# A change to a kernel

A Trainium2 kernel in raw Bass. Each change is traced through the code before it is run; then its result is given, and at the end why.

## The inputs

The reference program's inputs, by name, type and shape:

~~~text
x: float32 [50000, 128]
src: int32 [12500]
dst: int32 [12500]
edge_attr_128: float32 [12500, 128]
edge_attr_20: float32 [12500, 20]
edge_weight: float32 [12500]
L0_gnn_bn_weight: float32 [128]
L0_gnn_bn_bias: float32 [128]
L0_gnn_bn_mean: float32 [128]
L0_gnn_bn_var: float32 [128]
L0_gnn_t: float32 []
L0_gnn_W1: float32 [128, 256]
L0_gnn_b1: float32 [256]
L0_gnn_ln_weight: float32 [256]
L0_gnn_ln_bias: float32 [256]
L0_gnn_W2: float32 [256, 128]
L0_gnn_b2: float32 [128]
L1_gnn_w1: float32 [128, 128]
L1_gnn_b1: float32 [128]
L1_gnn_w2: float32 [128, 128]
L1_gnn_b2: float32 [128]
L1_gnn_gamma: float32 [128]
L1_gnn_beta: float32 [128]
L2_gnn_W_in2f: float32 [128, 128]
L2_gnn_W_f1: float32 [20, 128]
L2_gnn_b_f1: float32 [128]
L2_gnn_W_f2: float32 [128, 128]
L2_gnn_b_f2: float32 [128]
L2_gnn_W_o1: float32 [128, 128]
L2_gnn_b_o1: float32 [128]
L2_gnn_W_o2: float32 [128, 128]
L2_gnn_b_o2: float32 [128]
L3_gnn_W1l: float32 [128, 128]
L3_gnn_b1l: float32 [128]
L3_gnn_W1r: float32 [128, 128]
L3_gnn_W2l: float32 [128, 128]
L3_gnn_b2l: float32 [128]
L3_gnn_W2r: float32 [128, 128]
~~~

## The kernel

This version passes the check below. Parts that the changes do not touch are left out, as marked.

~~~python
import concourse.bass as bass
import numpy as np
from concourse import mybir
from contextlib import ExitStack
F32, BF16, I32 = mybir.dt.float32, mybir.dt.bfloat16, mybir.dt.int32
ALU, ACT, AX = mybir.AluOpType, mybir.ActivationFunctionType, mybir.AxisListType
N, E, D, RBF = 50000, 12500, 128, 20
P, R = 125, 4
G = P * R
NG, EG = N // G, E // G
SPLIT = 112
U = 4
EPS = 1e-5
NOWHERE = 100000
# ... lines 15 to 25 left out
class At:
    def __init__(self, k, c):
        self.k, self.c = k, c
        self.slot = c % U
# ... lines 30 to 37 left out
def wait(eng, sem, at, per=1, late=0, base=0):
# ... lines 39 to 43 left out
def wait_slot(eng, sems, at, per=16, late=0):
# ... lines 45 to 58 left out
def rows(table, at, base=0):
    ap = table[bass.ds(at.n * G + base, G), :] if not at.fixed() else table[at.n * G + base:at.n * G + base + G, :]
# ... lines 61 to 67 left out
    def sem(self, name):
        self.taken.append(self.nc.alloc_semaphore(name=name))
        return self.taken[-1]
# ... lines 71 to 76 left out
def sem_list(K, name, n=U):
    return [K.sem(f"{name}{i}") for i in range(n)]
def setup(nc, K, I):
    def keep(name, shape, dt=F32):
        return K.ctx.enter_context(nc.sbuf_tensor(name, shape, dt))
    def sem(name):
        return K.sem(name)
    K.ident = keep("ident", [128, 128])
    K.eps, K.one, K.tiny = keep("eps", [128, 1]), keep("one", [128, 1]), keep("tiny", [128, 1])
    K.bn_sum, K.fold, K.bs, K.bo = keep("bn_sum", [128, 2]), keep("fold", [128, 8]), keep("bs", [128, 1]), keep("bo", [128, 1])
    K.last = keep("last", [P, EG, R])
    K.spc, K.alone = keep("spc", [128, 128]), keep("alone", [128, 128])
    K.ones3 = keep("ones3", [128, 128], BF16)
    K.ones_all = K.ones3
    K.col = {n: i for i, n in enumerate(COLS)}
    K.cols = keep("cols", [128, len(COLS)])
    K.mats = keep("mats", [128, 1920])
    K.W1c, K.W2 = K.mats[:, 0:256], K.mats[:, 256:512].rearrange("p (h n) -> p h n", h=2)
    K.wi = {n: i for i, n in enumerate(WEIGHTS)}
    K.bo2_rows = K.mats[:, 1792:1920]
    K.wf1 = keep("wf1", [RBF, 128])
    K.bias, K.bias_y = keep("bias", [128, 384], BF16), keep("bias_y", [128, 512], BF16)
    K.bias_s, K.bias_u = keep("bias_s", [128, 512], BF16), keep("bias_u", [128, 512], BF16)
    K.twice, K.cm = keep("twice", [128, 128]), keep("cm", [128, 128])
    K.same = keep("same", [128, E + 1], BF16)
    K.half, K.ob = keep("half", [128, 1]), keep("ob", [128, 1])
# ... lines 103 to 109 stand in the diff
        def tmp(name, shape, dt=F32):
            return ctx.enter_context(nc.sbuf_tensor(name, shape, dt))
        rows_ = tmp("brows", [128, 384])
        part = [tmp(f"bpart{i}", [128, 384], BF16) for i in range(3)]
        rest = [tmp(f"brest{i}", [128, 384]) for i in range(2)]
        mean, mean2 = tmp("mean_w", [128, 2]), tmp("mean_w2", [128, 4])
        fl, fl2 = tmp("fl", [P, EG, R]), tmp("fl2", [P, EG, R])
        doubled, centred = sem("doubled"), sem("centred")
        cols_in, mats_in, rows_in, idx_in, f1_in = sem("cols_in"), sem("mats_in"), sem("rows_in"), sem("idx_in"), sem("f1_in")
        consts, made, sq, split, wide, slots = sem("consts"), sem("made"), sem("sq"), sem("split"), sem("wide"), sem("slots")
        with nc.Block() as block:
# ... lines 121 to 147 left out
            def _(pool):
# ... lines 149 to 153 left out
                nc.gpsimd.iota(K.slot[:, :, :], pattern=[[G, EG], [1, R]], base=N, channel_multiplier=R).then_inc(slots, 1)
# ... lines 155 to 157 left out
            def _(dve):
                chain = [0]
                def link(ins):
                    chain[0] += 1
                    ins.then_inc(made, 1)
                    dve.wait_ge(made, chain[0])
# ... lines 164 to 166 left out
                for a, b in ((0, 256), (256, 384)):
                    link(nc.vector.reduce_sum(mean[:, 0:1], rows_[:, a:b], AX.X))
# ... lines 169 to 186 left out
                link(nc.vector.reduce_sum(mean[:, 0:1], K.W1c, AX.X))
                link(nc.vector.tensor_scalar(mean[:, 1:2], mean[:, 0:1], 1.0 / 256, None, ALU.mult))
                link(nc.vector.tensor_scalar(K.W1c, K.W1c, mean[:, 1:2], None, ALU.subtract))
                link(nc.vector.reduce_sum(mean2[:, 0:2], K.W2, AX.X))
                link(nc.vector.tensor_scalar(mean2[:, 2:4], mean2[:, 0:2], 1.0 / 128, None, ALU.mult))
                for h in range(2):
                    link(nc.vector.tensor_scalar(K.W2[:, h, :], K.W2[:, h, :], mean2[:, 2 + h:3 + h], None, ALU.subtract))
                dve.wait_ge(sq, 2)
                link(nc.vector.tensor_tensor(K.c("s0"), K.c("tmp"), K.c("bn_weight"), ALU.mult))
                link(nc.vector.tensor_tensor(K.c("o0"), K.c("s0"), K.c("bn_mean"), ALU.mult))
                link(nc.vector.tensor_tensor(K.c("o0"), K.c("bn_bias"), K.c("o0"), ALU.subtract))
                dve.wait_ge(centred, 1)
# ... lines 199 to 204 stand in the diff
                link(nc.vector.tensor_scalar(fl2[:, :, :], fl[:, :, :], float(NOWHERE), None, ALU.mult))
                link(nc.vector.tensor_tensor(K.to_d[:, :, :], K.dst, fl2[:, :, :], ALU.add))
def scatter_rows(nc, pool, table, idx, data, sem, limit):
    for g in range(EG):
        for r in range(R):
            pool.indirect_dma_start(out=table, out_offset=bass.IndirectOffsetOnAxis(ap=idx[:, g, r:r + 1], axis=0),
                                    in_=data(g, r), in_offset=None, bounds_check=limit,
                                    oob_is_err=False).then_inc(sem, 16)
def gather_rows(nc, pool, data, table, idx, sem, before=lambda g: None):
    for g in range(EG):
        before(g)
        for r in range(R):
            pool.indirect_dma_start(out=data(g, r), out_offset=None, in_=table,
                                    in_offset=bass.IndirectOffsetOnAxis(ap=idx[:, g, r:r + 1], axis=0)).then_inc(sem(g), 16)
# ... lines 219 to 224 left out
def past(eng, sem, t, per=1):
    if t >= 0:
        eng.wait_ge(sem, (t + 1) * per)
# ... lines 228 to 242 left out
class Deferred:
    def __init__(self, nc, K, ctx):
        self.nc, self.K, self.count = nc, K, 0
        self.made, self.rows_in = K.sem("df_made"), K.sem("df_rows")
        self.rows, self.rest = [ctx.enter_context(nc.sbuf_tensor(f"df_{n}", [128, 2 * D], F32)) for n in ("rows", "rest")]
        self.part = [ctx.enter_context(nc.sbuf_tensor(f"df_part{i}", [128, 2 * D], BF16)) for i in range(3)]
        self.mean = ctx.enter_context(nc.sbuf_tensor("df_mean", [128, 2], F32))
    def load(self, sp):
        sp.dma_start(self.rows[:, :], self.K.I["brows"][:, 384:640]).then_inc(self.rows_in, 16)
    def link(self, dve, ins):
        self.count += 1
        ins.then_inc(self.made, 1)
        dve.wait_ge(self.made, self.count)
    def centre(self, dve, block):
        nc, mean = self.nc, self.mean
        self.link(dve, nc.vector.reduce_sum(mean[:, 0:1], block, AX.X))
        self.link(dve, nc.vector.tensor_scalar(mean[:, 1:2], mean[:, 0:1], 1.0 / 128, None, ALU.mult))
        self.link(dve, nc.vector.tensor_scalar(block, block, mean[:, 1:2], None, ALU.subtract))
    def on_vector(self, dve, n):
        nc, K, rows, rest, part = self.nc, self.K, self.rows, self.rest, self.part
# ... lines 263 to 268 left out
        elif n == 2:
            dve.wait_ge(self.rows_in, 16)
            self.centre(dve, rows[:, 0:D])
            self.centre(dve, rows[:, D:2 * D])
            self.link(dve, nc.vector.tensor_scalar(K.cm[:, :], K.ident[:, :], 1.0, -1.0 / 128, ALU.mult, ALU.add))
        elif n == 3:
            self.link(dve, nc.vector.tensor_copy(part[0][:, :], rows[:, :]))
            self.link(dve, nc.vector.tensor_tensor(rest[:, :], rows[:, :], part[0][:, :], ALU.subtract))
            self.link(dve, nc.vector.tensor_copy(part[1][:, :], rest[:, :]))
            self.link(dve, nc.vector.tensor_tensor(rows[:, :], rest[:, :], part[1][:, :], ALU.subtract))
            self.link(dve, nc.vector.tensor_copy(part[2][:, :], rows[:, :]))
# ... lines 280 to 286 left out
def gen_all(nc, K, out):
    ctx = ExitStack()
    def sb(n, shape, dt=F32, k=2):
        return [ctx.enter_context(nc.sbuf_tensor(f"g_{n}{i}", shape, dt)) for i in range(k)]
    def sem(n):
        return K.sem(f"g_{n}")
# ... lines 293 to 297 left out
    NX = 8
# ... lines 299 to 304 left out
    with ctx:
        X = sb("x", [128, G], k=NX)
# ... lines 307 to 311 left out
        node = sb("node", [P, N // P], I32, k=1)[0]
        pen = sb("pen", [128, E], BF16, k=1)[0]
        dT = sb("dT", [128, CH + 1], I32)
        XS, XD, AT = sb("xs", [P, R, D], k=3), sb("xd", [P, R, D], k=3), sb("at", [128, G], k=3)
# ... lines 316 to 323 left out
        xsT, hn, xdT, xdc, m2, ms, lg, mx0, mx, c1, d1, d2, ex, me, den, num, lden, inv, ag, ha, same, pens = [sem(n) for n in (
            "xsT", "hn", "xdT", "xdc", "m2", "ms", "lg", "mx0", "mx", "c1", "d1", "d2", "ex", "me", "den", "num", "lden", "inv",
            "ag", "ha", "same", "pens")]
        df = Deferred(nc, K, ctx)
        shifted = sem("shifted")
        noded, map_init, map_set, map_got = [sem(n) for n in ("noded", "map_init", "map_set", "map_got")]
        with nc.Block() as block:
            @block.gpsimd
            def _(pool):
                nc.gpsimd.iota(node[:, :], pattern=[[1, N // P]], base=0, channel_multiplier=N // P).then_inc(noded, 1)
                for g in range(EG):
                    past(pool, xsT, g - 3)
                    for r in range(R):
                        pool.indirect_dma_start(out=XS[g % 3][:, r, :], out_offset=None, in_=K.I["x"],
                                                in_offset=bass.IndirectOffsetOnAxis(ap=K.src[:, g, r:r + 1], axis=0)).then_inc(xs_in[g % 3], 16)
                    past(pool, xdT, g - 3)
                    for r in range(R):
                        pool.indirect_dma_start(out=XD[g % 3][:, r, :], out_offset=None, in_=K.I["x"],
                                                in_offset=bass.IndirectOffsetOnAxis(ap=K.dst[:, g, r:r + 1], axis=0)).then_inc(xd_in[g % 3], 16)
# ... lines 343 to 346 left out
                    for h in range(2 * g, min(2 * g + 2, EG)):
                        for r in range(R):
                            pool.indirect_dma_start(out=K.M, out_offset=bass.IndirectOffsetOnAxis(ap=K.to_d[:, h, r:r + 1], axis=0),
                                                    in_=K.slot[:, h, r:r + 1], in_offset=None, bounds_check=N - 1,
                                                    oob_is_err=False).then_inc(map_set, 16)
                    for h in range(max(0, 2 * g - 26), EG if g == EG - 1 else max(0, 2 * g - 24)):
                        for r in range(R):
                            pool.indirect_dma_start(out=K.from_[:, h, r:r + 1], out_offset=None, in_=K.M,
                                                    in_offset=bass.IndirectOffsetOnAxis(ap=K.src[:, h, r:r + 1], axis=0)).then_inc(map_got, 16)
                pool.wait_ge(map_got, 16 * EG * R)
            @block.sync
            def _(sp):
                def load(q, t):
                    past(sp, o, q - NX)
                    sp.dma_start(X[q % NX][:, :], K.I["xT"][128 * t:128 * t + 128, :]).then_inc(x_in[q % NX], 16)
# ... lines 362 to 364 left out
                def store(q):
                    kind, t = seq[q]
                    base = G * t + (N if kind == "edge" else 0)
# ... lines 368 to 370 left out
                def clear(q):
                    kind, t = seq[q]
                    move(sp, slots_of(K.acc, t, N if kind == "edge" else 0), zero[:, :], cleared)
# ... lines 374 to 383 left out
                df.load(sp)
# ... lines 385 to 389 left out
                move(sp, slots_of(K.acc, EG, N), zero[:, :], cleared)
# ... lines 391 to 395 left out
            def _(pe):
                def first(q, b):
# ... lines 398 to 415 left out
                def second(q):
                    past(pe, x1, q - 2)
                    for j in range(R):
                        nc.tensor.matmul(pO[q % 2][0:P, D * j:D * j + D], X[q % NX][:, P * j:P * j + P], K.twice[:, :], start=j == 0, stop=False)
# ... lines 420 to 431 left out
                def turn_xd(q, g):
                    past_slot(pe, xd_in, g, 64)
                    bank_free(("xd", g))
                    for j in range(R):
                        m = nc.tensor.transpose(pE[:, P * j:P * j + P], XD[g % 3][:, j, :], K.ident[0:P, 0:P])
                    m.then_inc(xdT, 1)
                uses = []
                walk(seq, [(-1, "edge", lambda q, g: uses.append(("xd", g))), (-8, "edge", lambda q, g: uses.append(("xs", g)))])
# ... lines 440 to 444 left out
                walk(seq, [(1, "all", lambda q: first(q, 0)), (-1, "edge", turn_xd), (1, "all", lambda q: first(q, 1)), (2, "all", turn_z),
                           (3, "all", second), (-8, "edge", turn_xs)])
            @block.scalar
            def _(act):
                def hidden(q):
# ... lines 450 to 455 left out
                    nc.scalar.activation(HT[q % 2][:, :], X[q % NX][:, :], ACT.Relu, bias=K.ob[:, :], scale=K.c("s0")).then_inc(hid, 1)
# ... lines 457 to 492 left out
                def own(q, g):
                    past(act, xdT, g)
                    past(act, o, q - NX)
                    nc.scalar.activation(X[q % NX][:, :], pE[:, 0:G], ACT.Identity, bias=K.half[:, :]).then_inc(xdc, 1)
# ... lines 497 to 515 left out
            def _(dve):
                def reduce(q):
                    past(dve, sq, 2 * q + 1)
                    past(dve, ls, q - 2)
                    nc.vector.reduce_sum(SS[q % 2][:, :], SQ[q % 2][:, :, :], AX.X).then_inc(red, 1)
# ... lines 521 to 526 left out
                def reduce_o(q):
                    past(dve, sqo, q)
                    past(dve, lo, q - 2)
                    nc.vector.reduce_sum(SO[q % 2][:, :], SQO[q % 2][:, :, :], AX.X).then_inc(so, 1)
# ... lines 531 to 535 left out
                def shift(q, t):
                    dve.wait_ge(x_in[q % NX], landed[q])
                    nc.vector.tensor_scalar(X[q % NX][:, :], X[q % NX][:, :], K.half[:, :], None, ALU.add).then_inc(shifted, 1)
# ... lines 539 to 605 left out
                walk(seq, [(0, "all", lambda q: df.on_vector(dve, q)), (-5, "edge", maximum), (1, "all", reduce), (-4, "edge", fall), (4, "all", reduce_o), (-1, "edge", share),
# ... lines 607 to 609 left out
class Prepared:
    def __init__(self, nc, K, bank, ctx):
        self.nc, self.K, self.bank = nc, K, bank
        self.made, self.told = K.sem("pr_made"), K.sem("pr_told")
        self.count = 0
    def link(self, dve, ins):
        self.count += 1
        ins.then_inc(self.made, 1)
        dve.wait_ge(self.made, self.count)
    def on_tensor(self, pe, n):
        nc, K, bank = self.nc, self.K, self.bank
# ... lines 621 to 627 left out
        nc, K, bank = self.nc, self.K, self.bank
# ... lines 629 to 637 left out
def gin(nc, K):
# ... lines 639 to 647 left out
    ctx = ExitStack()
    with ctx:
        def sb(n, shape, dt=F32, k=2):
            return [ctx.enter_context(nc.sbuf_tensor(f"gin_{n}{i}", shape, dt)) for i in range(k)]
        def sem(n):
            return K.sem(f"gin_{n}")
        X, HR = sb("x", [P, 2 * R, D], k=4), sb("hr", [P, 2 * R, D], k=3)
        XE, HE, XS = sb("xe", [P, R, D]), sb("he", [P, R, D]), sb("xs", [P, R, D], k=4)
        XT, UT, SUM = sb("xT", [128, G]), sb("uT", [128, G]), sb("sum", [128, G])
        SU = sb("su", [128, NQ], k=1)[0]
        QR, ACC, QD = sb("qr", [P, R * D]), sb("acc", [P, R * D]), sb("qd", [P, D], k=1)[0]
        map_, mask, neg = sb("map", [NG, G], I32, k=1)[0], sb("mask", [128, G], BF16, k=1)[0], sb("neg", [128, 128], BF16, k=1)[0]
        now, before = sb("now", [EG, G], I32, k=1)[0], sb("before", [EG, G], I32, k=1)[0]
# ... lines 661 to 663 left out
        xin, ein, got, kept, stored, stored_e = [sem_list(K, f"gin_{n}", k) for n, k in (
            ("xin", 4), ("ein", 2), ("got", 4), ("kept", 4), ("stored", 3), ("stored_e", 2))]
        xT, xs, sT, scan, u, ut, sq, acc, zeroed, hp, hr, masked, small_in, placed, made, turned, inv, totals = [sem(n) for n in (
            "xT", "xs", "sT", "scan", "u", "ut", "sq", "acc", "zeroed", "hp", "hr", "masked", "small_in", "placed", "made", "turned", "inv", "totals")]
        pr = Prepared(nc, K, pR[2], ctx)
        def rows_of(q):
            kind, t = seq[q]
            return X[t // 2 % 4][:, t % 2 * R:t % 2 * R + R, :] if kind == "node" else XE[t % 2][:, :, :]
# ... lines 672 to 674 left out
        with nc.Block() as block:
            @block.gpsimd
            def _(pool):
                nc.gpsimd.iota(place[:, :], pattern=[[1, G]], base=1, channel_multiplier=G,
                               allow_small_or_imprecise_dtypes=True).then_inc(placed, 1)
                for g in range(EG):
                    past(pool, sT, g - 4)
                    past_slot(pool, kept, g - 4, 32)
                    for r in range(R):
                        pool.indirect_dma_start(out=XS[g % 4][:, r, :], out_offset=None, in_=K.x1,
                                                in_offset=bass.IndirectOffsetOnAxis(ap=K.from_[:, g, r:r + 1], axis=0)).then_inc(got[g % 4], 16)
            @block.sync
            def _(sp):
                def load(q):
                    kind, t = seq[q]
                    if kind == "node":
                        if t % 2 == 0:
                            if t >= 8:
                                past(sp, xT, node_at[t - 7])
                            move(sp, halves(X[t // 2 % 4]), pair_of(K.x1, t // 2), xin[t // 2 % 4])
                    else:
                        if t >= 2:
                            past(sp, xT, dst_at[t - 2])
                        move(sp, flat(XE[t % 2]), slots_of(K.x1, t, N), ein[t % 2])
                def keep(q):
                    kind, g = seq[q]
                    if kind == "dst":
                        past_slot(sp, got, g, 16 * R)
                        move(sp, slots_of(K.xs1, g), flat(XS[g % 4]), kept[g % 4])
                def store(q):
                    kind, t = seq[q]
                    past(sp, hr, q)
                    if kind == "dst":
                        move(sp, slots_of(K.h, t, N), flat(HE[t % 2]), stored_e[t % 2])
# ... lines 709 to 713 left out
                for i in range(-6, NQ + 4):
                    if 0 <= i + 6 < NQ:
                        load(i + 6)
                    if 0 <= i < NQ:
                        keep(i)
# ... lines 719 to 731 left out
            def _(pe):
                def turn_s(q):
                    kind, g = seq[q]
                    if kind == "dst":
                        past_slot(pe, got, g, 16 * R)
# ... lines 737 to 751 left out
                def first(q):
# ... lines 753 to 776 left out
                for i in range(NQ + 2):
# ... lines 778 to 785 left out
                    if 0 <= i - 1 < NQ:
                        first(i - 1)
# ... lines 788 to 792 left out
            def _(act):
# ... lines 794 to 798 left out
                def square(q):
                    past(act, hp, q)
                    past(act, acc, q - 2)
# ... lines 802 to 813 left out
            def _(dve):
# ... lines 815 to 830 left out
                def add(q):
                    past(dve, sq, q)
                    past(dve, acc, q - 2)
                    past(dve, zeroed, 1)
                    nc.vector.tensor_tensor(ACC[q % 2][:, :], ACC[q % 2][:, :], QR[q % 2][:, :], ALU.add).then_inc(acc, 1)
                chain = [0]
                def link(ins):
                    chain[0] += 1
                    ins.then_inc(made, 1)
                    dve.wait_ge(made, chain[0])
# ... lines 841 to 865 left out
                nc.vector.tensor_scalar(mask[0:NG, :].rearrange("t (r p) -> t r p", r=R), map_[:, :].rearrange("t (p r) -> t r p", r=R),
                                        N - 0.5, None, ALU.is_gt).then_inc(masked, 1)
# ... lines 868 to 879 left out
                nc.vector.reduce_sum(K.bn_sum[:, 0:1], SU[:, :], AX.X).then_inc(totals, 1)
                past(dve, acc, NQ - 1)
                nc.vector.tensor_tensor(ACC[0][:, :], ACC[0][:, :], ACC[1][:, :], ALU.add).then_inc(totals, 1)
                past(dve, totals, 1)
                nc.vector.reduce_sum(QD[:, :], ACC[0][:, :].rearrange("p (r d) -> p d r", r=R), AX.X).then_inc(totals, 1)
# ... lines 885 to 887 left out
class Fold:
    def __init__(self, nc, K, pm, pa):
        self.nc, self.K, self.pm, self.pa = nc, K, pm, pa
        self.made, self.sq, self.e, self.ln, self.pc, self.hm = [K.sem(f"bn_{n}") for n in ("made", "sq", "e", "ln", "pc", "hm")]
        self.c = [K.fold[:, i:i + 1] for i in range(8)]
    def on_vector(self, dve):
        nc, K, c, n = self.nc, self.K, self.c, 1.0 / N
        chain = [0]
        def link(ins):
            chain[0] += 1
            ins.then_inc(self.made, 1)
            dve.wait_ge(self.made, chain[0])
# ... lines 900 to 917 left out
        nc, K, c = self.nc, self.K, self.c
# ... lines 919 to 928 left out
        nc, K = self.nc, self.K
# ... lines 930 to 932 left out
class Scaled:
    def __init__(self, nc, K, name, ctx, width=D):
        self.nc, self.K, self.width = nc, K, width
        self.sq_rows = ctx.enter_context(nc.sbuf_tensor(f"{name}_sq", [P, R, width], F32))
        self.s, self.l, self.r = [[ctx.enter_context(nc.sbuf_tensor(f"{name}_{n}{i}", [P, R], F32)) for i in range(2)] for n in "slr"]
# ... lines 938 to 942 left out
    def reduce(self, dve, k):
        past(dve, self.squared, k)
        past(dve, self.logged, k - 2)
        self.nc.vector.reduce_sum(self.s[k % 2][:, :], self.sq_rows[:, :, :], AX.X).then_inc(self.summed, 1)
# ... lines 947 to 967 left out
class Pairs:
    def __init__(self, nc, K, name, ctx):
        self.nc, self.K = nc, K
        self.sq_rows = ctx.enter_context(nc.sbuf_tensor(f"{name}_sq", [P, 2 * R, D], F32))
        self.s, self.l, self.r = [[ctx.enter_context(nc.sbuf_tensor(f"{name}_{n}{i}", [P, 2 * R], F32)) for i in range(2)] for n in "slr"]
# ... lines 973 to 977 left out
    def reduce(self, dve, k):
        past(dve, self.squared, k)
        past(dve, self.logged, k - 2)
        self.nc.vector.reduce_sum(self.s[k % 2][:, :], self.sq_rows[:, :, :], AX.X).then_inc(self.summed, 1)
# ... lines 982 to 996 left out
class Nodes:
    def __init__(self, nc, K, out, name, ctx, first, count, banks, outs=3):
        def sb(n, shape, dt=F32, k=2):
            return [ctx.enter_context(nc.sbuf_tensor(f"{name}_{n}{i}", shape, dt)) for i in range(k)]
        def sem(n):
            return K.sem(f"{name}_{n}")
        self.nc, self.K, self.table, self.begin, self.count = nc, K, out, first, count
        self.pH, self.pA, self.pX, self.pU, self.pC = banks
        self.outs = outs
        self.X, self.H, self.OUT = [sb(n, [P, 2 * R, D], k=k) for n, k in (("x", 3), ("h", 3), ("out", outs))]
# ... lines 1007 to 1015 left out
    def load(self, sp, k):
        if k < self.count:
# ... lines 1018 to 1020 left out
            move(sp, halves(self.X[k % 3]), pair_of(self.K.x1, self.begin + k), self.xin[k % 3])
# ... lines 1022 to 1116 left out
    def residual(self, dve, k, h):
        if k < self.count:
# ... lines 1119 to 1122 left out
            self.nc.vector.scalar_tensor_tensor(out=self.half(self.A[k % 2], h), in0=self.half(self.X[k % 3], h), scalar=2.0,
# ... lines 1124 to 1153 left out
class LateNodes(Nodes):
    def __init__(self, nc, K, out, name, ctx, first, count, banks):
        super().__init__(nc, K, out, name, ctx, first, count, banks, 2)
        self.WAS = [ctx.enter_context(nc.sbuf_tensor(f"{name}_was{i}", [P, 2 * R, D], F32)) for i in range(2)]
        self.SET = [ctx.enter_context(nc.sbuf_tensor(f"{name}_set{i}", [P, 2 * R], I32)) for i in range(2)]
# ... lines 1159 to 1191 left out
def nodes_alone(nc, K, out, count, side, ahead):
    ctx = ExitStack()
    with ctx:
        n = Nodes(nc, K, out, "al", ctx, 0, count, (K.ps[0], K.ps[1:3], K.ps[3:5], K.ps[5], K.pairs[3]))
        with nc.Block() as block:
# ... lines 1197 to 1204 left out
                        ahead(sp)
                n.all_stored(sp)
            @block.tensor
            def _(pe):
                nodes_on_pe(n, pe)
            @block.scalar
            def _(act):
                nc.scalar.preload_act_table_set("natural_log_exp_and_others")
                nodes_on_act(n, act)
            @block.vector
            def _(dve):
# ... lines 1216 to 1223 stand in the diff
            return [ctx.enter_context(nc.sbuf_tensor(f"{name}_{n}{i}", shape, dt)) for i in range(k)]
        def sem(n):
            return K.sem(f"{name}_{n}")
        X, H = sb("x", [P, R, D], k=3), sb("h", [P, R, D], k=3)
        F, EW, SR = sb("f", [RBF, G], k=3), sb("ew", [128, G], k=4), sb("sr", [P, G], I32, k=4)
        BT, XT, AB, SP, WT, SUM, MT = [sb(n, [128, G]) for n in ("bT", "x2T", "ab", "sp", "wT", "sum", "mT")]
        A, X2, MR, SEL = sb("a", [P, R, D]), sb("x2", [P, R, D], k=3), sb("mr", [P, R, D]), sb("sel", [P, R, G])
        RM = sb("rm", [P, R])
        SC, FR, CNT, DL = [sb(n, [P, EG, R], k=1)[0] for n in ("sc", "fr", "cnt", "dl")]
        order = ctx.enter_context(nc.sbuf_tensor("ef_order", [P, R, G], F32))
        trash = ctx.enter_context(nc.sbuf_tensor("ef_trash", [P, R], F32))
        inside, diff = [ctx.enter_context(nc.sbuf_tensor(n, [P, EG, R], F32)) for n in ("ef_inside", "ef_diff")]
        na = Scaled(nc, K, f"{name}_na", ctx)
        pT, pB, pX, pH, pG, pW, pM, pC = K.ps
# ... lines 1238 to 1249 stand in the diff
                                        pattern=[[P, R], [-1, G]], channel_multiplier=1).then_inc(tr, 1)
                nc.gpsimd.iota(trash[:, :], pattern=[[P, R]], base=N + E, channel_multiplier=1,
                               allow_small_or_imprecise_dtypes=True).then_inc(tr, 1)
                for k in range(rounds):
                    past(pool, cr, k)
                    past(pool, fi, k)
                    past(pool, added, k - 1, 16 * R)
                    sum_round(pool, K, CR, last - k, added)
                    if k >= 1:
                        h_rows(pool, K, CR, last - k + 1, got_h)
                past(pool, added, rounds - 1, 16 * R)
            @block.sync
            def _(sp):
                def load(k):
                    g = last - k
                    past(sp, a, k - 3)
                    past(sp, hT, k - 3)
                    move(sp, flat(H[k % 3]), slots_of(K.h, g, N), xin[k % 3])
                    move(sp, flat(X[k % 3]), slots_of(K.x1, g, N), xin[k % 3])
# ... lines 1269 to 1271 left out
                    past(sp, sel, k - 4)
                    sp.dma_start(EW[k % 4][:, :], K.I["ew"][g:g + 1, :].to_broadcast([128, G])).then_inc(sin[k % 4], 16)
                    sp.dma_start(SR[k % 4][:, :], K.I["srow"][g:g + 1, :].to_broadcast([P, G])).then_inc(sin[k % 4], 16)
                def keep(k):
                    past(sp, x2, k)
                    move(sp, slots_of(K.x2d, last - k), flat(X2[k % 3]), kept[k % 3])
                for i in range(EG + 3):
                    if i < EG:
                        load(i)
                    if i >= 3:
                        keep(i - 3)
# ... lines 1283 to 1285 left out
            def _(pe):
# ... lines 1287 to 1308 left out
                def first(k):
# ... lines 1310 to 1325 left out
                def combine(k):
                    past(pe, mr, k)
                    past(pe, sel, k)
                    past(pe, cr, k - 1)
# ... lines 1330 to 1333 left out
                    m.then_inc(cp, 1)
                bn.on_tensor(pe)
                steps(EG, [(0, turn), (0, first), (1, second), (1, turn_x2), (2, turn_m), (0, turn_back), (1, project), (2, combine)])
            @block.scalar
            def _(act):
# ... lines 1339 to 1354 left out
                    nc.scalar.activation(AB[k % 2][:, :], AB[k % 2][:, :], ACT.Exp, scale=-1.0).then_inc(e1, 1)
                def log(k):
                    past(act, e1, k)
                    nc.scalar.activation(AB[k % 2][:, :], AB[k % 2][:, :], ACT.Ln, bias=K.one[:, :]).then_inc(l1, 1)
                def positive(k):
                    past(act, g1, k)
                    past(act, wp, k - 2)
                    nc.scalar.activation(SP[k % 2][:, :], pG[:, 0:G], ACT.Relu, bias=K.c("bf1")).then_inc(rl, 1)
                def rows_m(k):
                    past(act, mT, k)
                    past(act, cp, k - 2)
# ... lines 1366 to 1371 stand in the diff
                steps(EG, [(1, na.log_of(act)), (1, lambda k: na.exp(act, k, rm)), (0, relu_b), (3, keep_c), (0, size), (0, positive),
                           (1, copy_x2), (0, expo), (2, rows_m), (0, lambda k: na.square(act, k, flat(A[k % 2]), a)), (0, log)])
            @block.vector
            def _(dve):
                def residual(k):
                    past(dve, back, k)
                    past_slot(dve, xin, k, 64)
                    past(dve, x2, k - 2)
                    nc.vector.scalar_tensor_tensor(out=A[k % 2][:, :, :], in0=X[k % 3][:, :, :], scalar=2.0, in1=banked(pB),
                                                   op0=ALU.mult, op1=ALU.add).then_inc(a, 1)
                def only_last(k):
                    past(dve, na.root, k)
                    past(dve, x2, k - 2)
                    nc.vector.tensor_tensor(RM[k % 2][:, :], na.r[k % 2][:, :], K.last[:, last - k, :], ALU.mult).then_inc(rm, 1)
# ... lines 1386 to 1390 left out
                def sums(k):
# ... lines 1392 to 1394 left out
                    c = G * (last - k)
# ... lines 1396 to 1413 left out
                def select(k):
                    i, g = k % 2, last - k
                    past_slot(dve, sin, k, 32)
                    past(dve, cp, k - 2)
# ... lines 1418 to 1421 left out
                    m.then_inc(sel, 1)
                def indices(n, lo, hi):
                    trashed = trash[:, :].rearrange("p (o r) -> p o r", o=1).to_broadcast([P, hi - lo, R])
                    past(dve, sel, last - lo)
                    nc.vector.tensor_tensor(DL[:, lo:hi, :], trashed, FR[:, lo:hi, :], ALU.subtract).then_inc(dl, 1)
                    past(dve, dl, n)
                    nc.vector.scalar_tensor_tensor(out=DL[:, lo:hi, :], in0=CNT[:, lo:hi, :], scalar=1.5, in1=DL[:, lo:hi, :],
                                                   op0=ALU.is_gt, op1=ALU.mult).then_inc(df, 1)
                    past(dve, df, n)
                    nc.vector.tensor_tensor(K.first[:, lo:hi, :], DL[:, lo:hi, :], FR[:, lo:hi, :], ALU.add).then_inc(fi, 1)
                def indices_of(k):
                    if k < rounds:
                        indices(k, last - k, last - k + 1)
                bn.on_vector(dve)
                dve.wait_ge(tr, 3)
                nc.vector.tensor_scalar(SC[:, :, :], K.src, 1.0, None, ALU.mult).then_inc(sc, 1)
                nc.vector.tensor_scalar(FR[:, :, :], K.from_[:, :, :], 1.0, None, ALU.mult).then_inc(sc, 1)
                dve.wait_ge(sc, 2)
                steps(EG, [(1, only_last), (2, indices_of), (1, apply), (1, select), (1, weights), (0, residual), (1, sums),
                           (0, na.reduce_of(dve)), (0, soft), (1, product)])
                indices(rounds, 0, EG - rounds)
                past(dve, fi, rounds)
                nc.vector.tensor_tensor(diff[:, :, :], K.from_[:, :, :], K.slot[:, :, :], ALU.subtract).then_inc(rows_a, 1)
                nc.vector.tensor_scalar(inside[:, :, :], K.from_[:, :, :], N - 0.5, None, ALU.is_gt).then_inc(rows_a, 1)
                dve.wait_ge(rows_a, 2)
                nc.vector.scalar_tensor_tensor(out=diff[:, :, :], in0=diff[:, :, :], scalar=float(E), in1=inside[:, :, :],
                                               op0=ALU.add, op1=ALU.mult).then_inc(rows_a, 1)
                dve.wait_ge(rows_a, 3)
                nc.vector.scalar_tensor_tensor(out=K.of_h3[:, :, :], in0=K.slot[:, :, :], scalar=float(N), in1=diff[:, :, :],
                                               op0=ALU.subtract, op1=ALU.add).then_inc(rows_b, 1)
                dve.wait_ge(rows_b, 1)
def sum_round(pool, K, CR, g, added):
    for r in range(R):
        pool.indirect_dma_start(out=K.acc, out_offset=bass.IndirectOffsetOnAxis(ap=K.first[:, g, r:r + 1], axis=0),
                                in_=CR[:, g, r * D:r * D + D], in_offset=None, compute_op=ALU.add).then_inc(added, 16)
def h_rows(pool, K, CR, m, got_h):
    for r in range(R):
        pool.indirect_dma_start(out=CR[:, m, r * D:r * D + D], out_offset=None, in_=K.h,
                                in_offset=bass.IndirectOffsetOnAxis(ap=K.from_[:, m, r:r + 1], axis=0)).then_inc(got_h, 16)
def sums_and_gather(K, CR, rounds, added, got_h, ins):
    def side(pool):
        h_rows(pool, K, CR, EG - rounds, got_h)
        for i, k in enumerate(range(rounds, EG)):
            past(pool, added, i - 1, 16 * R)
            sum_round(pool, K, CR, EG - 1 - k, added)
            if i >= 1:
                h_rows(pool, K, CR, EG - k, got_h)
        past(pool, added, EG - rounds - 1, 16 * R)
        h_rows(pool, K, CR, 0, got_h)
        for k in range(4):
            ins.get(pool, k)
        pool.wait_ge(got_h, 16 * R * EG)
    def ahead(sp):
        sp.wait_ge(added, 16 * R * (EG - rounds))
        for k in range(3):
            if k < 2:
                ins.load(sp, k)
            ins.load_d(sp, k)
# ... lines 1480 to 1489 stand in the diff
        return self.CR[:, k, :].rearrange("p (r d) -> p r d", r=R)
    def load(self, sp, k):
        move(sp, flat(self.X[k % 2]), slots_of(self.K.xs1, k), self.xin[k % 2])
    def load_d(self, sp, k):
        move(sp, flat(self.XD[k % 3]), slots_of(self.K.x2d, k), self.din[k % 3])
        move(sp, flat(self.YD[k % 3]), slots_of(self.K.acc, k, N), self.din[k % 3])
# ... lines 1496 to 1503 stand in the diff
    with ctx:
        def sb(n, shape, dt=F32, k=2):
            return [ctx.enter_context(nc.sbuf_tensor(f"{name}_{n}{i}", shape, dt)) for i in range(k)]
        def sem(n):
            return K.sem(f"{name}_{n}")
        X, Y, XD, YD = ins.X, ins.Y, ins.XD, ins.YD
        xin, din, got, IV = ins.xin, ins.din, ins.got, ins.IV
        K.taken += xin + din + got
        BT, YT, YTD = sb("bT", [128, G]), sb("yT", [128, G]), sb("ydT", [128, G])
        A, B, BD, C = sb("a", [P, R, D]), sb("b", [P, R, D], k=3), sb("bd", [P, R, D], k=3), ins.slot
        AB, SP, ABD, SPD = sb("ab", [128, G]), sb("sp", [128, G]), sb("abd", [128, G]), sb("spd", [128, G])
        XT, XTD, HT, HTD = sb("x3T", [128, G]), sb("x3dT", [128, G]), sb("hT", [128, G]), sb("hdT", [128, G])
        SUM, ME = sb("sum", [128, G]), sb("me", [128, G])
        HR, HRD = sb("hr", [P, R, D]), sb("hrd", [P, R, D])
# ... lines 1518 to 1520 left out
        kept_s, kept_d, kept_x, kept_t = [sem_list(K, f"em_{n}", 3) for n in ("kept_s", "kept_d", "kept_x", "kept_t")]
# ... lines 1522 to 1524 left out
            "rld", "spd", "upd", "b", "x3", "updd", "bd", "x3d", "x3T", "xt", "x3dT", "xdt", "u", "ht", "scan", "me", "ud", "htd",
            "bk", "hr", "bkd", "hrd", "cs", "done")]
        with nc.Block() as block:
            @block.gpsimd
            def _(pool):
                def get(k):
                    if k >= 4:
                        past(pool, yT, k - 4)
                        ins.get(pool, k)
                def put(k):
# ... lines 1535 to 1542 stand in the diff
                    pool.wait_ge(sent[i], 16 * R * ((EG - i + 3) // 4))
            @block.sync
            def _(sp):
                def load(k):
                    past(sp, a, k - 2)
                    if k >= 2:
                        ins.load(sp, k)
                def load_d(k):
                    past(sp, bd, k - 3)
                    past(sp, ydT, k - 3)
                    past(sp, me, k - 3)
                    if k >= 3:
                        ins.load_d(sp, k)
# ... lines 1556 to 1574 left out
            def _(pe):
                def turn(k):
                    past(pe, ydt, k - 1)
                    for j in range(R):
                        m = nc.tensor.transpose(pT[:, P * j:P * j + P], ins.slot(k)[:, j, :], K.ident[0:P, 0:P])
                    m.then_inc(hT, 1)
                def turn_y(k):
                    past(pe, bt, k)
                    past_slot(pe, got, k, 16 * R)
                    for j in range(R):
                        m = nc.tensor.transpose(pT[:, P * j:P * j + P], Y[k % 4][:, j, :], K.ident[0:P, 0:P])
                    m.then_inc(yT, 1)
                def turn_yd(k):
                    past_slot(pe, din, k, 80)
                    past(pe, yt, k)
                    for j in range(R):
                        m = nc.tensor.transpose(pT[:, P * j:P * j + P], YD[k % 3][:, j, :], K.ident[0:P, 0:P])
# ... lines 1592 to 1598 left out
                def first(k):
# ... lines 1600 to 1665 left out
                steps(EG, [(1, update_d), (0, turn), (2, back_hd), (0, turn_y), (0, turn_back), (1, turn_x3), (0, first),
# ... lines 1667 to 1733 left out
            def _(dve):
                def residual(k):
# ... lines 1736 to 1738 left out
                    nc.vector.scalar_tensor_tensor(out=A[k % 2][:, :, :], in0=X[k % 2][:, :, :], scalar=2.0, in1=banked(pB),
# ... lines 1740 to 1769 left out
                def join_d(k):
# ... lines 1771 to 1774 left out
                    nc.vector.tensor_tensor(BD[k % 3][:, :, :], XD[k % 3][:, :, :], banked(pO), ALU.add).then_inc(bd, 1)
# ... lines 1776 to 1793 left out
                def apply_c(k):
                    past(dve, nc_.root, k)
                    past(dve, hT, k)
                    nc.vector.tensor_tensor(C(k), banked(pC), nc_.times(k), ALU.mult).then_inc(done, 1)
# ... lines 1798 to 1800 left out
def edges_last(nc, K, out):
    name = "el"
    ctx = ExitStack()
    with ctx:
        def sb(n, shape, dt=F32, k=2):
            return [ctx.enter_context(nc.sbuf_tensor(f"{name}_{n}{i}", shape, dt)) for i in range(k)]
        def sem(n):
            return K.sem(f"{name}_{n}")
        n = LateNodes(nc, K, out, "lt", ctx, NG // 2 - LATE, LATE, (K.ps[0], K.ps[1:3], K.ps[3:5], K.ps[5], K.pairs[3]))
        NH = EG - 1
        H, XD = sb("h", [P, R, D], k=NH), sb("xd", [P, R, D], k=3)
        HT, SUM, ME, IV, HTD = sb("hT", [128, G]), sb("sum", [128, G]), sb("me", [128, G]), sb("iv", [128, G]), sb("hdT", [128, G], k=3)
        C = sb("c", [P, R, D], k=3)
        norm = Scaled(nc, K, f"{name}_n", ctx)
        pT, pC = K.ps[1:3], K.ps[3:5]
        got, din, sent = sem_list(K, "el_got", NH), sem_list(K, "el_din", 3), sem_list(K, "el_sent", 3)
        hT, ht, scan, me, cs, c, done = [sem(n) for n in ("hT", "ht", "scan", "me", "cs", "c", "done")]
        with nc.Block() as block:
            @block.gpsimd
            def _(pool):
                def get(k):
                    past(pool, hT, k - NH)
                    for r in range(R):
                        pool.indirect_dma_start(out=H[k % NH][:, r, :], out_offset=None, in_=K.h3,
                                                in_offset=bass.IndirectOffsetOnAxis(ap=K.of_h3[:, k, r:r + 1], axis=0)).then_inc(got[k % NH], 16)
                def put(k):
                    past(pool, done, k)
                    for r in range(R):
                        pool.indirect_dma_start(out=out, out_offset=bass.IndirectOffsetOnAxis(ap=K.to_d[:, k, r:r + 1], axis=0),
                                                in_=C[k % 3][:, r, :], in_offset=None, bounds_check=N - 1,
# ... lines 1831 to 1839 left out
            def _(sp):
                def load(k):
# ... lines 1842 to 1844 left out
                    move(sp, flat(XD[k % 3]), slots_of(K.x3d, k), din[k % 3])
# ... lines 1846 to 1856 left out
            def _(pe):
                def turn(k):
                    past_slot(pe, got, k, 16 * R)
# ... lines 1860 to 1879 left out
            def _(act):
# ... lines 1881 to 1886 left out
                steps(EG, [(1, lambda k: norm.square(act, k, flat(C[k % 3]), c)), (0, copy), (1, norm.log_of(act)),
                           (1, lambda k: norm.exp(act, k, done))])
            @block.vector
            def _(dve):
# ... lines 1891 to 1901 left out
                def residual(k):
                    past(dve, cs, k)
                    past_slot(dve, sent, k - 3, 16 * R)
                    nc.vector.tensor_tensor(C[k % 3][:, :, :], XD[k % 3][:, :, :], banked(pC[k % 2]), ALU.add).then_inc(c, 1)
                def apply(k):
                    past(dve, norm.root, k)
                    nc.vector.tensor_tensor(C[k % 3][:, :, :], C[k % 3][:, :, :], norm.times(k), ALU.mult).then_inc(done, 1)
# ... lines 1909 to 1912 left out
def program(nc, I, out):
    K = Kit(nc)
    K.I = I
    K.ctx = ExitStack()
    with K.ctx:
        K.pairs = [K.ctx.enter_context(nc.psum_tensor(f"banks{i}", [128, 1024], F32)) for i in range(4)]
        K.ps = [K.pairs[i // 2][:, 512 * (i % 2):512 * (i % 2) + 512] for i in range(8)]
        K.M = nc.dram_tensor("row_of", [N, 1], I32).ap()
        K.acc = nc.dram_tensor("acc", [N + E + G, D], F32).ap()
        K.x1 = nc.dram_tensor("x1", [N + E, D], F32).ap()
        K.h = nc.dram_tensor("h", [N + E, D], F32).ap()
        K.xs1, K.x2d, K.x3d = [nc.dram_tensor(n, [E, D], F32).ap() for n in ("x1_of_src", "x2_of_dst", "x3_of_dst")]
        K.h3 = nc.dram_tensor("h3", [2 * E, D], F32).ap()
        K.h3dT = nc.dram_tensor("h3_of_dst_T", [EG * 128, G], F32).ap()
        K.inv = nc.dram_tensor("inverse_count", [EG, G], F32).ap()
        setup(nc, K, I)
        K.end_phase()
        def sem(n):
            return K.sem(n)
        gen_all(nc, K, out)
        K.end_phase()
# ... lines 1934 to 1945 stand in the diff
        K.end_phase()
        edges_middle(nc, K, out, ins)
        K.end_phase()
        big.close()
        edges_last(nc, K, out)
        K.end_phase()
def laid_out(inputs):
    a = {k: np.asarray(v) for k, v in inputs.items()}
    vec = {"g0": a["L0_gnn_ln_weight"][0:128], "g1": a["L0_gnn_ln_weight"][128:256], "c0": a["L0_gnn_ln_bias"][0:128],
           "c1": a["L0_gnn_ln_bias"][128:256], "t": np.broadcast_to(a["L0_gnn_t"].reshape(1), (128,))}
    mats = [a["L0_gnn_W1"], a["L0_gnn_W2"][0:128], a["L0_gnn_W2"][128:256], a["L1_gnn_w1"], a["L1_gnn_w2"], a["L2_gnn_W_in2f"],
# ... lines 1957 to 1963 left out
    out = {
# ... lines 1965 to 1970 left out
        "cols": np.stack([a[k] if k else vec[n] for n, k in VECS], axis=1),
        "mats": np.concatenate(mats, axis=1),
        "brows": np.broadcast_to(np.concatenate(brows), (128, 640)),
        "idx": np.concatenate([by_slot(a["src"].astype(np.int32)), by_slot(dst), by_slot(np.concatenate([dst[1:], end]))], axis=1),
# ... lines 1975 to 1991 left out
~~~

## The check

Each version is built for the chip and then run in the instruction-level simulator with its race detector on. The run must end, and the outputs must be finite and agree with the reference within bounds. A version can fail by a data race, a semaphore race, a deadlock, NaN or inf, wrong values, a read of memory that it has not written, or a refusal by the build. The simulator fills memory that was never written with NaN and refuses most reads of bytes that still belong to an earlier tile. The race detector takes semaphore waits and drains, with what follows from them, as order. Queue order serves between TensorE's matmuls and transposes, except in the row-tile case below; on another engine it does not order a compute instruction's write after an earlier compute instruction's read, whatever the distance. It also counts as data races, when nothing orders them, two engines on one PSUM bank and 32-partition quadrant, reads included; two matmuls from different row tiles of one tiling mode into one bank and quadrant; and two Pool instructions in which different Q7 cores both read or both write the same 16 partitions, the cores being counted from each operand's start partition. A wait on an engine's compute instruction covers its earlier compute instructions. Most reads of SBUF or PSUM bytes last written under another tensor's name are refused, padding included.

## Change 1, to the kernel above

~~~diff
--- before.py
+++ after.py
@@ -103,7 +103,9 @@
     K.b2c, K.b1s, K.b1d = [keep(n, [128, 1]) for n in ("b2c", "b1s", "b1d")]
     idx = keep("idx", [P, 3, EG, R], I32)
     K.src, K.dst, nxt = idx[:, 0], idx[:, 1], idx[:, 2]
-    K.from_, K.first, K.of_h3, K.to_d, K.slot = [keep(n, [P, EG, R], I32) for n in ("from_", "first_", "of_h3", "to_d", "d_slot")]
+    K.of_h3, K.to_d, K.slot = [keep(n, [P, EG, R], I32) for n in ("of_h3", "to_d", "d_slot")]
+    K.from_all, K.first_all = [keep(n, [128, EG, R], I32) for n in ("from_", "first_")]
+    K.from_, K.first = K.from_all[0:P], K.first_all[0:P]
     K.c = lambda n: K.cols[:, K.col[n]:K.col[n] + 1]
     K.W = lambda n: K.mats[:, 512 + 128 * K.wi[n]:640 + 128 * K.wi[n]]
     with ExitStack() as ctx:
@@ -199,6 +201,8 @@
                 link(nc.vector.tensor_scalar(K.half[:, :], K.ps[0][:, 0:1], 0.25, None, ALU.mult))
                 link(nc.vector.tensor_tensor(K.ob[:, :], K.c("s0"), K.half[:, :], ALU.mult))
                 link(nc.vector.tensor_tensor(K.ob[:, :], K.c("o0"), K.ob[:, :], ALU.subtract))
+                link(nc.vector.memset(K.from_all[:, :, :], 0))
+                link(nc.vector.memset(K.first_all[:, :, :], NOWHERE))
                 dve.wait_ge(idx_in, 16)
                 link(nc.vector.tensor_tensor(fl[:, :, :], K.dst, nxt, ALU.is_equal))
                 link(nc.vector.tensor_scalar(K.last[:, :, :], fl[:, :, :], -1.0, 1.0, ALU.mult, ALU.add))
@@ -1216,8 +1220,8 @@
                 steps(count, [(1, on(n.apply_a, dve)), (1, on(n.add_alone, dve)), (3, on(n.apply_c, dve)), (0, on(n.residual, dve, 0)),
                               (1, on(n.reduce_b, dve)), (0, on(n.residual, dve, 1)), (1, on(n.apply_b, dve)), (0, on(n.reduce_a, dve)),
                               (2, on(n.reduce_c, dve))])
-def edges_first(nc, K, CR, rounds, got_h):
-    name, last = "ef", EG - 1
+def edges_first(nc, K, CR_all, rounds, got_h):
+    name, last, CR = "ef", EG - 1, CR_all[0:P]
     ctx = ExitStack()
     with ctx:
         def sb(n, shape, dt=F32, k=2):
@@ -1238,12 +1242,13 @@
         bn = Fold(nc, K, pC, pM)
         xin, fin, sin, kept = [sem_list(K, f"{name}_{n}", k) for n, k in (("xin", 3), ("fin", 3), ("sin", 4), ("kept", 3))]
         (hT, bt, back, a, rm, x2, x2T, xt, hp, scan, g1, ab, e1, l1, rl, sp_, wp, wt, mt, mT, mr, sc, sel, dl, df, fi, cp, cr, tr, added,
-         rows_a, rows_b) = [sem(n) for n in (
+         rows_a, rows_b, blank) = [sem(n) for n in (
             "hT", "bt", "back", "a", "rm", "x2", "x2T", "xt", "hp", "scan", "g1", "ab", "e1", "l1", "rl", "sp", "wp", "wt", "mt", "mT", "mr",
-            "sc", "sel", "dl", "df", "fi", "cp", "cr", "tr", "added", "rows_a", "rows_b")]
+            "sc", "sel", "dl", "df", "fi", "cp", "cr", "tr", "added", "rows_a", "rows_b", "blank")]
         with nc.Block() as block:
             @block.gpsimd
             def _(pool):
+                nc.gpsimd.memset(CR_all[96:128, :, :], 0.0).then_inc(blank, 1)
                 nc.gpsimd.memset(order[:, :, :], 1.0).then_inc(tr, 1)
                 pool.wait_ge(tr, 1)
                 nc.gpsimd.affine_select(out=order[:, :, :], in_=order[:, :, :], compare_op=ALU.is_ge, fill=0.0, base=0,
@@ -1366,6 +1371,8 @@
                     nc.scalar.activation(flat(MR[k % 2]), pM[0:P, :], ACT.Copy).then_inc(mr, 1)
                 def keep_c(k):
                     past(act, cp, k)
+                    if k == 0:
+                        past(act, blank, 0)
                     nc.scalar.activation(CR[:, last - k, :], pC[0:P, :], ACT.Copy).then_inc(cr, 1)
                 nc.scalar.preload_act_table_set("natural_log_exp_and_others")
                 bn.on_scalar(act)
@@ -1480,10 +1487,11 @@
     return side, ahead
 class Inputs:
     def __init__(self, nc, K, CR, ctx):
-        def sb(n, k):
-            return [ctx.enter_context(nc.sbuf_tensor(f"em_{n}{i}", [P, R, D], F32)) for i in range(k)]
-        self.K, self.CR = K, CR
-        self.X, self.XD, self.YD, self.Y = sb("x", 2), sb("xd", 3), sb("yd", 3), sb("y", 4)
+        def sb(n, k, rows=P):
+            return [ctx.enter_context(nc.sbuf_tensor(f"em_{n}{i}", [rows, R, D], F32)) for i in range(k)]
+        self.K, self.CR_all, self.CR = K, CR, CR[0:P]
+        self.X, self.XD, self.YD, self.Y_all = sb("x", 2), sb("xd", 3), sb("yd", 3), sb("y", 4, 128)
+        self.Y = [y[0:P] for y in self.Y_all]
         self.IV = [ctx.enter_context(nc.sbuf_tensor(f"em_iv{i}", [128, G], F32)) for i in range(3)]
         self.xin, self.din, self.got = K.lasting("em_xin", 2), K.lasting("em_din", 3), K.lasting("em_got", 4)
     def slot(self, k):
@@ -1496,8 +1504,8 @@
         sp.dma_start(self.IV[k % 3][:, :], self.K.inv[k:k + 1, :].to_broadcast([128, G])).then_inc(self.din[k % 3], 16)
     def get(self, pool, k):
         for r in range(R):
-            pool.indirect_dma_start(out=self.Y[k % 4][:, r, :], out_offset=None, in_=self.K.acc,
-                                    in_offset=bass.IndirectOffsetOnAxis(ap=self.K.from_[:, k, r:r + 1], axis=0)).then_inc(self.got[k % 4], 16)
+            pool.indirect_dma_start(out=self.Y_all[k % 4][:, r, :], out_offset=None, in_=self.K.acc,
+                                    in_offset=bass.IndirectOffsetOnAxis(ap=self.K.from_all[:, k, r:r + 1], axis=0)).then_inc(self.got[k % 4], 16)
 def edges_middle(nc, K, out, ins):
     name = "em"
     ctx = ExitStack()
@@ -1535,8 +1543,8 @@
                     past(pool, done, k)
                     past_slot(pool, sent, k - 1, 16 * R)
                     for r in range(R):
-                        pool.indirect_dma_start(out=out, out_offset=bass.IndirectOffsetOnAxis(ap=K.first[:, k, r:r + 1], axis=0),
-                                                in_=C(k)[:, r, :], in_offset=None, bounds_check=N - 1,
+                        pool.indirect_dma_start(out=out, out_offset=bass.IndirectOffsetOnAxis(ap=K.first_all[:, k, r:r + 1], axis=0),
+                                                in_=ins.CR_all[:, k, r * D:r * D + D], in_offset=None, bounds_check=N - 1,
                                                 oob_is_err=False).then_inc(sent[k % 4], 16)
                 steps(EG, [(0, get), (5, put)])
                 for i in range(4):
@@ -1934,12 +1942,13 @@
         gin(nc, K)
         K.end_phase()
         big = ExitStack()
-        CR = big.enter_context(nc.sbuf_tensor("combined", [P, EG, R * D], F32))
+        CR_all = big.enter_context(nc.sbuf_tensor("combined", [128, EG, R * D], F32))
+        CR = CR_all[0:P]
         ROUNDS, PAIRS = 10, NG // 2 - LATE
         got_h = K.lasting("h_got", 1)[0]
-        edges_first(nc, K, CR, ROUNDS, got_h)
+        edges_first(nc, K, CR_all, ROUNDS, got_h)
         K.end_phase()
-        ins = Inputs(nc, K, CR, big)
+        ins = Inputs(nc, K, CR_all, big)
         side, ahead = sums_and_gather(K, CR, ROUNDS, sem("added"), got_h, ins)
         nodes_alone(nc, K, out, PAIRS, side, ahead)
         K.taken.append(got_h)
~~~

### Trace

1. The diff, hunk by hunk.
- Setup allocation: `from_` and `first_` grow from [125, 25, 4] to [128, 25, 4] I32 as `K.from_all` and `K.first_all`. `K.from_` and `K.first` become `[0:P]` views.
- Setup VectorE: two linked memsets, `from_all` to 0 and `first_all` to 100000.
- `edges_first` takes `CR_all`, and `CR` is `CR_all[0:P]`.
- New semaphore `blank`. Pool memsets `CR_all[96:128]` to 0.0 and increments `blank`.
- `keep_c(0)` on ScalarE waits for `blank >= 1`.
- `Inputs`: the four `em_y` tiles get 128 rows as `Y_all`; `Y` and `CR` are views of 125 rows.
- `Inputs.get` gathers into `Y_all` with offsets from `from_all`, 128 partitions.
- `put` in `edges_middle` scatters from `ins.CR_all` with offsets from `first_all`, 128 partitions.
- `program`: `combined` becomes [128, 25, 512] F32.

2. Space. Each tile changes only its partition count. Bytes per partition stay 400 for each index tile, 2048 for each `em_y`, and 25·512·4 = 51200 for `combined`. The allocator reserves those bytes on all 128 partitions either way, so SBUF use does not grow. One semaphore is added to the `edges_first` phase; the total cannot be formed from the printed lines.

3. Setup memsets. Both operands are SBUF I32 and start at partition 0; 0 and 100000 are exact in fp32. Each is wrapped in `link`, which increments `made` and waits for `chain[0]`, so the count follows the two extra links. Could an earlier writer of these bytes race? The printed Pool line in setup writes `K.slot` only. The printed writers of `K.from_` (the `map_got` gathers in `gen_all`) and of `K.first` (`indices` in `edges_first`) come after `K.end_phase()`, whose body is left out. Both write partitions 0 to 124, so 125 to 127 keep 0 and 100000.

4. The Pool memset of `CR_all[96:128, :, :]`. It covers 32 partitions from the start of a quadrant, 12800 fp32 each, in SBUF. It is the first write of those bytes under the name `combined`, after the `end_phase` that follows `gin`. It overlaps `CR` on partitions 96 to 124.
- ScalarE: `keep_c(0)` runs `past(act, blank, 0)`, which is `wait_ge(blank, 1)`, before writing `CR[:, 24, :]`. `keep_c(1)` to `keep_c(24)` are issued behind that wait on the same sequencer.
- Pool DMAs: `sum_round` for k = 0 follows `past(pool, cr, 0)`, and `cr` is incremented by the activation behind the `blank` wait. `h_rows` at k = 1 writes `CR[:, 24]` behind `past(pool, cr, 1)` and `added >= 64`.
- Cycle: the memset is Pool's first instruction and waits on nothing, so `blank` reaches 1. One increment, one wait value.
Every access to `CR` in this phase follows the memset.

5. Neighbours on Pool. The next instruction is `nc.gpsimd.memset(order[:, :, :], 1.0).then_inc(tr, 1)`, with no wait between the two memsets. The first Pool wait, `pool.wait_ge(tr, 1)`, comes after both. The Trainium skill, "GPSIMD Engine Reference", warns that each Q7 core starts its share of the next Pool instruction while other cores may still be writing the previous one, so program order is no barrier. Do different cores write the same 16 partitions, counted from each operand's start partition?
- `CR_all[96:128]` starts at 96: core 0 writes partitions 96 to 111, core 1 writes 112 to 127.
- `order` is [125, 4, 500] and starts at 0: core 6 writes 96 to 111, core 7 writes 112 to 124.
Partitions 96 to 111 are written by core 0 in the first memset and core 6 in the second; 112 onward by core 1 and core 7. The tensors differ, but the check's rule is stated on the 16 partitions, not on the bytes. Pool never waits on `blank`, no drain stands between them, and the `tr` wait orders only what follows it. The hunk prints the head of the Pool body in full, so no unseen line sits there. The pair is unordered on every schedule and matches the rule.

6. Later Pool instructions. `affine_select` and `iota(trash)` follow `wait_ge(tr, 1)`. A wait on an engine's compute instruction covers its earlier compute instructions, so these two are ordered after the new memset. Only the pair in step 5 is exposed.

7. `Inputs.get`. Offsets `from_all[:, k, r:r + 1]` are [128, 1] and the destination is [128, 128]; the counts agree. Partitions 125 to 127 carry index 0 and read row 0 of `K.acc`, inside its N + E + G rows. `clear(q)` zeroes node slots with base 0, so t = 0 writes row 0; the loop that calls it is left out. Is that read ordered after the accumulating scatters?
- k = 0 to 3: `side` calls `ins.get` after `past(pool, added, EG - rounds - 1, 16 * R)`, which is `added >= 15·64 = 960`, all 15 rounds of 4 DMAs.
- k = 4 to 24: the reads lie in the next phase; `past(pool, yT, k - 4)` frees slot k % 4 (k = 4 slot 0, k = 13 slot 1, k = 24 slot 0).
Each DMA still increments `got` by 16, so `past_slot(pe, got, k, 16 * R)` keeps its values. TensorE reads only `Y[k % 4]`, rows 0 to 124.

8. `put`. The source was `C(k)[:, r, :]`, which `slot` defines as `CR[:, k, :]` split into (r d); columns r·128 to r·128 + 127 are the same bytes, now with three more partitions. Partitions 125 to 127 of `combined` were zeroed in step 4's memset under that name for all k, and no printed line writes them afterwards. Their offsets are 100000, above `bounds_check=N - 1` = 49999, with `oob_is_err=False`, so no row of `out` is written for them. Had `first_all` been rewritten on those partitions the rows would land, but printed writers use the 125-row view. Increments of `sent` stay at 16 per DMA, 64 per k; `past(pool, done, k)` still guards rows 0 to 124.

9. `sum_round`, `h_rows` and the `gen_all` gathers keep 125-row views, and `sums_and_gather` is passed `CR`. `sum_round` passes no `bounds_check`, yet it reads `K.first` only after `past(pool, fi, k)`, so the 100000 fill is replaced on partitions 0 to 124 first. Shapes and waits there are unchanged.

10. Weighing. Setup, space, the `blank` wait and the widened DMAs close on printed lines, and the values would be unchanged. One fault remains: the two adjacent Pool memsets at the head of `edges_first`, where cores 0 and 1 of the first and cores 6 and 7 of the second write partitions 96 to 124 with no wait between them. It holds on every schedule and is met before any widened DMA runs. The doubt is whether the detector applies the rule across two tensors; its wording by partitions says it does. The forecast is a data race on Pool.

Verdict before the run: it fails with a data race (chance of passing: 10 in 100).

### Result

The version failed with a data race.

~~~text
RaceCondition: Serialization hazard (Pool instruction with Q7 core 0 writing SBUF partitions 96-111 then Pool instruction with Q7 core 6 writing SBUF partitions 96-111): the earlier instruction is Pool instruction #513 and engine Pool is only synchronized with Pool instructions through #512 when the current instruction issues; two Q7 cores both reading, or both writing, the same 16 SBUF partitions at the same time can corrupt data and hang the Pool engine (seen on trn2 hardware). Make the Pool engine wait for the earlier instruction's completion before it issues the current one.
Earlier instruction:
I-19242 :  PL Memset out=[dt.float32@combined_set+1228800:[[12800, 32], [1, 12800]]] mode=Const constant=0  update:S[ef_blank]++1
Current instruction:
I-19243 :  PL Memset out=[dt.float32@ef_order_set:[[2000, 125], [1, 2000]]] mode=Const constant=1065353216  update:S[ef_tr]++1
~~~

## Trying a fix

Step 5 found this fault: Pool #513 is the `CR_all[96:128]` memset that increments `ef_blank`, #514 the `order` memset, and synchronization reaches only #512. Pool must wait for `blank` between them. The new setup memsets are linked on VectorE, so the slip is not repeated there.

~~~diff
--- before.py
+++ after.py
@@ -1250,4 +1250,5 @@
             def _(pool):
                 nc.gpsimd.memset(CR_all[96:128, :, :], 0.0).then_inc(blank, 1)
+                pool.wait_ge(blank, 1)
                 nc.gpsimd.memset(order[:, :, :], 1.0).then_inc(tr, 1)
                 pool.wait_ge(tr, 1)
~~~

The wait holds the `order` memset until cores 0 and 1 have finished the first one. The memset itself waits on nothing, so `blank` reaches 1, and ScalarE can wait for the same count without conflict. No count or space changes. The remaining risk is a fault hidden so far in the 128-partition gathers or scatters, whose bytes, indices and bounds close on printed lines; passing is likely. Chance of passing: 88 in 100.

The patched version passed the check.

The run confirms that the added wait cures the fault and that the widened gathers and scatters pass the simulator; the patched version was not run on a chip. The setup fills were not tested alone. The number #514 for the `order` memset is inferred: the message numbers only #513 and #512 and lists that memset as I-19243. A VectorE memset guarded by `blank` is another place; it was not run.

## Why change 1 failed

The rule comes from the check: Pool instructions in which different Q7 cores both write, or both read, the same 16 partitions need order between them, the cores being counted from each operand's start, whichever tensors they write. Before the change the `order` memset opened this Pool body, and its printed compute neighbours there, `affine_select` and `iota`, also start at partition 0, so core and partitions agreed. The hazard is real on a chip: the message says that it can corrupt data and hang the Pool engine, as seen on trn2 hardware. This version was not run on a chip.

The trace in hindsight. Step 5 decided it. One clause of step 9 is too wide: `sum_round` reads `K.first` behind `past(pool, fi, k)` only in `edges_first`. Of the 15 calls in `side`, the first has no wait in front of it, since `past` with a negative count waits for nothing, and the others wait on `added` alone; there the filled rows rest on `indices(rounds, 0, EG - rounds)` and the `K.end_phase()` after it. That does not touch the verdict. The result settles the doubt of step 10: the detector applies the rule across two tensors. Step 5 cited the skill for the missing barrier and took the core count from the check. Steps 3, 4 and 7 rested on left-out lines (`K.end_phase()`, the loop calling `clear`), and step 2 left the semaphore total unformed. The patched version keeps those parts unchanged, so the simulator accepts them; the trace named no second fault, and the run showed none.

To carry over. When a Pool instruction is added whose operand starts at a partition other than 0, count the Q7 cores from each operand's start for it and for every Pool compute instruction not yet ordered against it, even on other tensors. If different cores both write, or both read, the same 16 partitions, the later instruction must be ordered after the earlier one's completion, for example by a semaphore wait on Pool between them.
